# A change to a kernel

A Trainium2 kernel in Tile for eight cores. Each change is traced through the code before it is run; then its result is given, and at the end why.

## The inputs

From the reference program:

~~~python
kernel_name = 'mk_hybrid_d1_jaxref_r8_21788d'
~~~

The reference program's inputs, by name, type and shape, before any split over the cores:

~~~text
L0_attn_a_x: bfloat16 [2, 1024, 256]
L0_attn_a_wq: bfloat16 [256, 256]
L0_attn_a_wk: bfloat16 [256, 64]
L0_attn_a_wv: bfloat16 [256, 64]
L0_attn_a_wo: bfloat16 [256, 256]
L0_attn_b_Wq: bfloat16 [256, 256]
L0_attn_b_bq: bfloat16 [256]
L0_attn_b_Wk: bfloat16 [256, 256]
L0_attn_b_bk: bfloat16 [256]
L0_attn_b_Wv: bfloat16 [256, 256]
L0_attn_b_bv: bfloat16 [256]
L0_attn_b_Wo: bfloat16 [256, 256]
L0_attn_b_bo: bfloat16 [256]
L0_ffn_w_gate_up: bfloat16 [2048, 256]
L0_ffn_w_down: bfloat16 [256, 1024]
~~~

## The kernel

This version passes the check below.

~~~python
from itertools import chain
import ml_dtypes
import numpy as np
import concourse.bass as bass
import concourse.tile as tile
from concourse import mybir
BF = mybir.dt.bfloat16
F32 = mybir.dt.float32
F16 = mybir.dt.float16
ACTF = mybir.ActivationFunctionType
ALU = mybir.AluOpType
AX = mybir.AxisListType
NEG = -1.0e30
PARTS = ((0, 160), (160, 256))
NSUB = (2, 1)
SPLIT = PARTS[0][1] // 32
BANKS = ((tuple(range(5)),), ((0, 1, 2, 7), (3, 4, 5, 6)))
def pieces(part, bank):
    lo, hi = PARTS[part]
    out, off = [], 0
    for j in BANKS[part][bank]:
        q0 = max(lo, 32 * j)
        out.append((j, off, q0 - lo, hi - q0))
        off += hi - q0
    return out, off
def _f16(a):
    return np.ascontiguousarray(a).astype(np.float16)
def _tables():
    freq = 10000.0 ** (-(np.arange(4) * (2.0 / 8)))
    row = np.arange(128) % 32
    d, quad = row // 4, row % 4
    sign = np.where(d % 2 == 0, -1.0, 1.0)
    def tab(pos, is_b):
        ph = pos[None, :] * freq[d // 2][:, None]
        return np.where(is_b[:, None], sign[:, None] * np.sin(ph), np.cos(ph))
    tk = tab(np.arange(1024).astype(np.float64), quad % 2 == 1)
    percore = np.zeros((4, 128, 256))
    mask = np.zeros((4, 128, 288))
    kap = np.arange(128)
    tau = np.arange(128) % 32
    kb = 4 * (kap % 32) + kap // 32
    for i in range(4):
        percore[i] = tab(4.0 * np.arange(256) + i, quad >= 2)
        mask[i, :, 0:128] = np.where(kap[None] <= 4 * tau[:, None] + i, 0, NEG)
        mask[i, :, 128:256] = np.where(kb[None] <= 4 * tau[:, None] + i, 0, NEG)
        mask[i, :, 256:288] = tau[:, None] == np.arange(32)[None]
    return _f16(tk), _f16(percore), mask.astype(ml_dtypes.bfloat16)
TICK = (850, 610)
class Side:
    def __init__(self, gen):
        self.gen, self.wake, self.over = gen, 0, False
    def step(self, now):
        if not self.over and now >= self.wake:
            try:
                self.wake = now + (next(self.gen) or 0)
            except StopIteration:
                self.over = True
    def drain(self):
        while not self.over:
            self.step(self.wake)
def input_shard_spec():
    return {"L0_attn_a_x": ("core_a", None, None)}
def kernel(tc, ins, outs):
    _Kernel(tc, ins, outs).run()
class _Kernel:
    def __init__(self, tc, ins, outs):
        self.tc, self.nc, self.ins, self.out = tc, tc.nc, ins, outs[0]
    def run(self):
        tc, nc = self.tc, self.nc
        with (
            tc.sbuf_pool(name="const", bufs=1) as cp,
            tc.sbuf_pool(name="work", bufs=2) as wp,
            tc.psum_pool(name="ps", bufs=1) as pp,
            tc.tile_pool(name="dram", bufs=1, space=bass.MemoryType.DRAM) as dp,
            nc.allow_non_contiguous_dma(reason="small bias loads"),
        ):
            self.cp, self.wp, self.pp, self.dp = cp, wp, pp, dp
            self.loads()
            self.acc = pp.tile([128, 2, 256], F32, name="acc", tag="acc", bufs=1)
            nc.vector.memset(self.acc[:], 0.0)
            self.nacc = 0
            self.pend = []
            self.held = False
            self.bank = None
            self.ybusy = True
            with tc.manual_schedule(engines={mybir.EngineType.PE, mybir.EngineType.DVE, mybir.EngineType.Activation, mybir.EngineType.Pool}):
                self.body()
    def drive(self, main, part, *sides):
        for _ in main:
            self.now += TICK[part]
            for side in sides:
                side.step(self.now)
    def together(self, goal, *others):
        while not goal.over:
            self.now += 100
            for q in (goal, *others):
                q.step(self.now)
    def body(self):
        self.now = 0
        self.done_at = []
        proj = Side(self.project_a())
        proj.step(0)
        first = Side(chain(self.tail_a(0), self.project_b(0)))
        self.drive(self.attention_a(0), 0, proj, first)
        proj.drain()
        self.drive(self.attention_a(1), 1, first)
        self.flush()
        second = Side(self.tail_a(1))
        self.together(first, second)
        self.drive(self.attention_b(0), 0, second)
        self.flush()
        first = Side(self.tail_b(0))
        self.together(second, first)
        proj = Side(self.project_b(1))
        proj.step(self.now)
        self.drive(self.attention_b(1), 1, proj, first)
        self.flush()
        second = Side(self.tail_b(1))
        self.together(second, first)
        first.drain()
    def loads(self):
        nc, cp, ins = self.nc, self.cp, self.ins
        tk_np, pc_np, mk_np = _tables()
        mk_d = nc.inline_tensor(mk_np, "masks")
        tk_d = nc.inline_tensor(tk_np, "rope_k")
        pc_d = nc.inline_tensor(pc_np, "percore")
        id_d = nc.inline_tensor(_f16(np.eye(128)), "ident")
        idb_d = nc.inline_tensor(np.eye(128).astype(ml_dtypes.bfloat16), "identb")
        self.pid = nc.partition_id()
        self.i = i = self.pid % 4
        self.b = self.pid // 4
        x = ins["L0_attn_a_x"]
        self.x_all = cp.tile([128, 8, 256], BF, name="x_all")
        xv = x[0].rearrange("(j p) d -> p j d", p=128)
        self.w3 = cp.tile([128, 2, 384], BF, name="w3")
        self.xT = cp.tile([128, 2, 1024], BF, name="xT")
        self.tk = cp.tile([128, 1024], F16, name="tk")
        self.pc = cp.tile([128, 256], F16, name="pc")
        self.mk = cp.tile([128, 288], BF, name="mk")
        self.ident = cp.tile([128, 128], F16, name="ident")
        S = SPLIT
        nc.sync.dma_start(out=self.x_all[:, 0:S], in_=xv[:, 0:S])
        for k, (n, a, b) in enumerate((("wk", 256, 320), ("wq", 0, 256), ("wv", 320, 384))):
            nc.scalar.dma_start(out=self.w3[:, :, a:b], in_=ins["L0_attn_a_" + n].rearrange("(c p) n -> p c n", p=128))
        nc.sync.dma_start_transpose(out=self.xT[:, :, 0 : 128 * S], in_=x[0, 0 : 128 * S])
        self.identb = cp.tile([128, 128], BF, name="identb")
        nc.scalar.dma_start(out=self.identb[:], in_=idb_d[:])
        nc.scalar.dma_start(out=self.tk[:], in_=tk_d[:])
        nc.sync.dma_start(out=self.x_all[:, S:8], in_=xv[:, S:8])
        nc.sync.dma_start_transpose(out=self.xT[:, :, 128 * S :], in_=x[0, 128 * S :])
        nc.sync.dma_start(out=self.ident[:], in_=id_d[:])
        nc.gpsimd.dma_start(
            out=self.pc[:], in_=pc_d[bass.ds(i, 1)].rearrange("o p f -> (o p) f")
        )
        nc.gpsimd.dma_start(
            out=self.mk[:], in_=mk_d[bass.ds(i, 1)].rearrange("o p f -> (o p) f")
        )
        self.ones = cp.tile([128, 128], BF, name="ones")
        nc.vector.memset(self.ones[:], 1.0 / 256)
        self.eps = cp.tile([128, 1], F32, name="eps")
        nc.vector.memset(self.eps[:], 1e-5)
        self.half = cp.tile([128, 8], F32, name="half")
        nc.vector.memset(self.half[:], -0.5)
        self.vauga = cp.tile([128, 8, 8, 32], BF, name="vauga")
        nc.vector.memset(self.vauga[:, :, :, 8:32], 1.0)
        warm = self.pp.tile([128, 128], F32, name="warm", tag="s", bufs=3)
        for _ in range(60):
            nc.tensor.matmul(warm[:], self.ones[:], self.ones[:], start=True, stop=True)
        zero = self.zero = cp.tile([128, 1024], BF, name="zero")
        nc.gpsimd.memset(zero[:], 0.0)
        self.on = [cp.tile([128, 16, 32], F16, name=f"on{k}") for k in range(2)]
        self.bqk = cp.tile([128, 2, 4], BF, name="bqk")
        self.wox = cp.tile([128, 8, 256], BF, name="wox")
        for t in (self.wox, *self.on, self.bqk):
            nc.gpsimd.memset(t[:], 0.0)
        self.x_own = []
        self.x2 = [None, None]
        self.hG = [None, None]
        self.sent = [False, False]
        self.KTb = cp.tile([128, 4, 1024], F16, name="KTb")
        self.QTb = cp.tile([128, 4, 256], F16, name="QTb")
        self.hB = cp.tile([128, 2, 1024], F16, name="hB")
        self.OTb = cp.tile([128, 4, 256], F16, name="OTb")
        self.vaugb = cp.tile([128, 8, 16, 32], BF, name="vaugb")
        self.rs = cp.tile([128, 8], F32, name="rsx")
        wo = ins["L0_attn_a_wo"].rearrange("(L g s d) n -> L g d s n", L=2, g=4, s=4)
        for L in range(2):
            for g in range(4):
                nc.sync.dma_start(out=self.wox[32 * g : 32 * g + 8, 4 * L : 4 * L + 4], in_=wo[L, g])
        self.wgu = cp.tile([128, 2, 2048], BF, name="wgu")
        nc.sync.dma_start_transpose(out=self.wgu[:], in_=ins["L0_ffn_w_gate_up"][:])
        self.wd = cp.tile([128, 8, 256], BF, name="wd")
        nc.sync.dma_start_transpose(out=self.wd[:], in_=ins["L0_ffn_w_down"][:])
        self.wqb, self.wkb = (cp.tile([128, 2, 512], BF, name=n) for n in ("wqb", "wkb"))
        for w, dst in (("Wq", self.wqb), ("Wk", self.wkb)):
            pad = self.dp.tile([16, 32 * 256], BF, name="pad" + w)
            nc.sync.dma_start(out=pad[:].rearrange("h (c f) -> (h c) f", c=8), in_=zero[:, 0:1024])
            nc.sync.dma_start(
                out=pad[:, 0:4096], in_=ins["L0_attn_b_" + w].rearrange("(h d) n -> h (d n)", d=16)
            )
            nc.sync.dma_start_transpose(out=dst[:], in_=pad[:].rearrange("h (d n) -> (h d) n", n=256))
        self.wvb = cp.tile([128, 2, 256], BF, name="wvb")
        nc.sync.dma_start_transpose(out=self.wvb[:], in_=ins["L0_attn_b_Wv"][:])
        pad = self.dp.tile([256, 512], BF, name="padWo")
        nc.sync.dma_start(out=pad[:].rearrange("(p c) f -> p (c f)", p=128), in_=zero[:, 0:1024])
        nc.sync.dma_start(
            out=pad[:].rearrange("n (h r) -> n h r", r=32)[:, :, 0:16],
            in_=ins["L0_attn_b_Wo"].rearrange("n (h d) -> n h d", d=16),
        )
        self.wob = cp.tile([128, 4, 256], BF, name="wob")
        nc.sync.dma_start_transpose(out=self.wob[:], in_=pad[:])
        for k, n in enumerate(("bq", "bk")):
            bv = ins["L0_attn_b_" + n].rearrange("(t g d) -> g d t", t=4, g=4)
            for g in range(4):
                nc.sync.dma_start(out=self.bqk[32 * g : 32 * g + 16, k], in_=bv[g])
        self.bvo = cp.tile([128, 2, 256], BF, name="bvo")
        nc.sync.dma_start(out=self.bvo[:, 0], in_=ins["L0_attn_b_bv"][:].partition_broadcast(128))
        nc.sync.dma_start(out=self.bvo[:, 1], in_=ins["L0_attn_b_bo"][:].partition_broadcast(128))
    def ybank(self, shape, name):
        return self.pp.tile(shape, F32, name=name, tag="y", bufs=1)
    def slot(self, shape, dt=F32, name="s"):
        return self.pp.tile(shape, dt, name=name, tag="s", bufs=3)
    def ln_T(self, src, part, tag, dt, dst):
        nc, wp = self.nc, self.wp
        ns = NSUB[part]
        n = (PARTS[part][1] - PARTS[part][0]) // ns
        st = wp.tile([n, ns, 6], F32, name="st" + tag, bufs=1)
        mv = wp.tile([n, ns, 2], F32, name="mv" + tag, bufs=1)
        rs = wp.tile([n, ns], F32, name="rs" + tag, bufs=1)
        h = wp.tile([n, ns, 256], dt, name="h" + tag, bufs=1)
        for k in range(ns):
            nc.vector.bn_stats(st[:, k], src[:, k])
        for k in range(ns):
            nc.vector.bn_aggr(mv[:, k], st[:, k])
        nc.gpsimd.tensor_scalar(rs[:], mv[:, :, 1], 1e-5, None, ALU.add)
        nc.gpsimd.tensor_tensor(rs[:], rs[:], self.half[0:n, 0:ns], ALU.pow)
        yield 900 + 1200 * ns // 2 + 700
        for k in range(ns):
            nc.vector.tensor_scalar(
                h[:, k], src[:, k], mv[:, k, 0:1], rs[:, k : k + 1], ALU.subtract, ALU.mult
            )
        yield 350 * ns + 100
        ps = self.slot([128, 2, 1024], dt, "tp")
        for k in range(ns):
            for c in range(2):
                nc.tensor.transpose(
                    ps[:, c, n * k : n * k + n], h[:, k, 128 * c : 128 * c + 128], self.ident[0:n, 0:n]
                )
        yield 500
        nc.vector.tensor_copy(dst[:], ps[:, :, 0 : n * ns])
        yield 500
    def attend(self, part, T, hd, kt, qt, vaug, kv_of, ot, mask, scale):
        banks = BANKS[part]
        for t in range(T):
            half = self.nacc % 2
            self.nacc += 1
            for b in range(len(banks)):
                p = self.scores(part, t, b, kt, qt, mask, scale)
                self.pend.append((part, t, b, p, half, hd, vaug, kv_of, ot, b == len(banks) - 1))
                yield
                if len(self.pend) > 2:
                    self.pv(*self.pend.pop(0))
                yield
    def warm(self, n):
        for k in range(n):
            for g in range(4):
                nc = self.nc
                nc.tensor.matmul(
                    self.acc[32 * g : 32 * g + 32, k % 2, 160:256],
                    self.zero[:, 0:32],
                    self.zero[:, 0:96],
                    start=False,
                    stop=False,
                    skip_group_check=True,
                )
    def flush(self):
        while self.pend:
            self.pv(*self.pend.pop(0))
    def scores(self, part, t, b, kt, qt, mask, scale):
        nc, wp = self.nc, self.wp
        lo, hi = PARTS[part]
        pcs, W = pieces(part, b)
        ps = [self.slot([128, 2, 512]) for _ in range(2)]
        for heads in ((0, 1), (2, 3)) if self.held else ((0, 1, 2, 3),):
            for j, off, q0, w in pcs:
                diag = 32 * j >= lo
                for g in heads if diag else ():
                    nc.tensor.matmul(
                        ps[g // 2][:, g % 2, off : off + 32],
                        mask[32 * g : 32 * g + 32],
                        self.mk[32 * g : 32 * g + 32, 256:288],
                        start=True,
                        stop=False,
                        skip_group_check=True,
                    )
                for g in heads:
                    nc.tensor.matmul(
                        ps[g // 2][:, g % 2, off : off + w],
                        kt(g, t, j),
                        qt[32 * g : 32 * g + 32, t, lo + q0 : hi],
                        start=not diag,
                        stop=True,
                        skip_group_check=True,
                    )
        out = []
        for pair in range(2):
            p = wp.tile([128, 2, W], BF, name="p", tag=f"p{part}", bufs=8)
            nc.scalar.activation(p[:], ps[pair][:, :, 0:W], ACTF.Exp, scale=scale)
            out.append(p)
        return out
    def pv(self, part, t, b, p, half, hd, vaug, kv_of, ot, last):
        nc, wp = self.nc, self.wp
        lo, hi = PARTS[part]
        nq = hi - lo
        acc = self.acc[:, half]
        jl = hi // 32 - 1
        pcs, W = pieces(part, b)
        for j, off, q0, w in pcs:
            for g in range(4):
                nc.tensor.matmul(
                    acc[32 * g : 32 * g + 32, q0:nq],
                    vaug[:, j, kv_of(g, t)],
                    p[g // 2][:, g % 2, off : off + w],
                    start=(j == 0),
                    stop=(j == jl),
                    skip_group_check=True,
                )
        self.warm(1)
        if not last or t % 2 == 0:
            return
        nb = nq // 32
        tr = wp.tile([128, 2 * nb, 32], F32, name="tr", tag=f"tr{part}")
        for k in range(2):
            nc.vector.transpose(
                tr[:, nb * k : nb * k + nb].rearrange("p a b -> p (a b)"), self.acc[:, k, 0:nq]
            )
        rl = wp.tile([128, 2 * nb, 1], F32, name="rl", tag=f"rl{part}")
        nc.vector.reciprocal(rl[:], tr[:, :, hd : hd + 1])
        on = self.on[t // 2 % 2]
        nc.vector.tensor_tensor(
            on[:, 0 : 2 * nb, 0:hd], tr[:, :, 0:hd], rl[:].to_broadcast([128, 2 * nb, hd]), ALU.mult
        )
        for k in range(2):
            nc.vector.transpose(
                ot[:, t - 1 + k, lo:hi], on[:, nb * k : nb * k + nb].rearrange("p a b -> p (a b)")
            )
        self.done_at += [self.now] * 2
    def out_proj(self, part, T, first, ot, w):
        lo, hi = PARTS[part]
        ns = NSUB[part]
        n = (hi - lo) // ns
        y = None
        for t in range(T):
            while len(self.done_at) <= first + t:
                yield 0
            if self.now < self.done_at[first + t] + 1900:
                yield self.done_at[first + t] + 1900 - self.now
            if y is None:
                while self.ybusy:
                    yield 0
                self.ybusy = True
                y = self.pp.tile([n, ns, 256], F32, name="y", tag="y", bufs=1)
            for a in range(ns):
                self.nc.tensor.matmul(
                    y[:, a],
                    ot[:, t, lo + n * a : lo + n * a + n],
                    w[:, t],
                    start=(t == 0 and a == 0),
                    stop=(t == T - 1),
                    skip_group_check=True,
                )
        return y
    def norm_ffn(self, x, part, dst, tag):
        nc, wp, pp = self.nc, self.wp, self.pp
        ns = NSUB[part]
        nq = PARTS[part][1] - PARTS[part][0]
        n = nq // ns
        hT = wp.tile([128, 2, nq], F16, name="hT" + tag, bufs=1)
        yield from self.ln_T(x, part, tag, F16, hT)
        hm = wp.tile([128, 8, nq], BF, name="hm" + tag, bufs=1)
        nb = 512 // (2 * nq)
        while self.ybusy or self.held:
            yield 0
        self.ybusy = self.held = True
        y = pp.tile([n, ns, 256], F32, name="y", tag="y", bufs=1)
        def down(ms, me):
            for m in range(ms, me):
                for a in range(ns):
                    nc.tensor.matmul(
                        y[:, a],
                        hm[:, m, n * a : n * a + n],
                        self.wd[:, m],
                        start=(m == 0 and a == 0),
                        stop=(m == 7),
                        skip_group_check=True,
                    )
        ps = self.slot([128, 2, 512], F32, "gu")
        L = nb * nq
        def gate_up(st):
            v = ps[:, st % 2, 0 : 2 * L].rearrange("p (k m q) -> p k m q", k=2, m=nb)
            for mm in range(nb):
                m = nb * st + mm
                for k in range(2):
                    for c in range(2):
                        nc.tensor.matmul(
                            v[:, k, mm],
                            self.wgu[:, c, 1024 * k + 128 * m : 1024 * k + 128 * m + 128],
                            hT[:, c],
                            start=(c == 0),
                            stop=(c == 1),
                        )
        def tanh(st):
            th = wp.tile([128, L], F32, name="th", tag=f"th{part}")
            nc.scalar.activation(th[:], ps[:, st % 2, 0:L], ACTF.Tanh, scale=0.5)
            return th
        def gating(st, th):
            sg = wp.tile([128, L], F32, name="sg", tag=f"sg{part}")
            nc.vector.scalar_tensor_tensor(sg[:], th[:], 1.0, ps[:, st % 2, 0:L], ALU.add, ALU.mult)
            nc.vector.tensor_tensor(
                hm[:, nb * st : nb * st + nb].rearrange("p m q -> p (m q)"), sg[:], ps[:, st % 2, L : 2 * L], ALU.mult
            )
        NS = 8 // nb
        late = len(self.pend) > 0
        for st in range(0, NS + 1, 2):
            if st < NS:
                gate_up(st)
                if not late:
                    ths = [tanh(st)]
                gate_up(st + 1)
                if late:
                    yield 500
                    ths = [tanh(st)]
                ths.append(tanh(st + 1))
            if st > 0:
                down(nb * (st - 2), nb * st)
            if st < NS:
                yield 500
                gating(st, ths[0])
                gating(st + 1, ths[1])
                if st + 2 == NS:
                    self.held = False
            yield 500
        nc.vector.scalar_tensor_tensor(dst[:], y[:], 0.5, x[:], ALU.mult, ALU.add)
        self.ybusy = False
    def project_a(self):
        nc, cp, wp = self.nc, self.cp, self.wp
        x = self.ins["L0_attn_a_x"]
        cm = self.slot([128, 384])
        for c in range(2):
            nc.tensor.matmul(cm[:], self.ones[:], self.w3[:, c], start=(c == 0), stop=(c == 1))
        wck = cp.tile([128, 2, 128], F16, name="wck")
        wcq = cp.tile([128, 2, 256], F16, name="wcq")
        def stats(a, b):
            mv = wp.tile([128, b - a, 2], F32, name="mvx", tag=f"mvx{a}", bufs=1)
            st = wp.tile([128, b - a, 6], F32, name="stx", tag=f"stx{a}", bufs=1)
            for j in range(a, b + 1):
                if j < b:
                    nc.vector.bn_stats(st[:, j - a], self.x_all[:, j])
                if j > a:
                    nc.vector.bn_aggr(mv[:, j - a - 1], st[:, j - a - 1])
            return mv
        rs = self.rs
        tkr = cp.tile([128, 1024], F16, name="tkr")
        pcr = cp.tile([128, 256], F16, name="pcr")
        xTo = cp.tile([128, 2, 256], BF, name="xTo")
        def spread(a, b):
            rh = wp.tile([128, 2, b - a], BF, name="rh", tag=f"rh{a}", bufs=1)
            nc.vector.tensor_copy(rh[:, 0], rs[:, a:b])
            nc.vector.tensor_tensor(rh[:, 1], rs[:, a:b], rh[:, 0], ALU.subtract)
            bc = self.slot([128, 8, 128]) if a == 0 else self.ybank([128, 4, 128], "bc")
            for j in range(b - a):
                for h in range(2):
                    nc.tensor.matmul(
                        bc[:, j],
                        rh[:, h, j : j + 1].to_broadcast([128, 128]),
                        self.identb[:],
                        start=(h == 0),
                        stop=(h == 1),
                    )
            return bc[:, 0 : b - a].rearrange("p j f -> p (j f)")
        def tables(a, b, bcf):
            nc.vector.tensor_tensor(tkr[:, 128 * a : 128 * b], self.tk[:, 128 * a : 128 * b], bcf, ALU.mult)
            nc.vector.tensor_tensor(
                pcr[:, 32 * a : 32 * b], self.pc[:, 32 * a : 32 * b], self.owned(bcf), ALU.mult
            )
        mv0 = stats(0, SPLIT)
        nc.scalar.activation(rs[:, 0:SPLIT], mv0[:, :, 1], ACTF.Sqrt, bias=self.eps[:])
        nc.vector.reciprocal(rs[:, 0:SPLIT], rs[:, 0:SPLIT])
        bcf = spread(0, SPLIT)
        nc.vector.tensor_tensor(
            wck[:], self.w3[:, :, 256:], cm[:, 256:].unsqueeze(1).to_broadcast([128, 2, 128]), ALU.subtract
        )
        nc.vector.tensor_tensor(
            wcq[:], self.w3[:, :, 0:256], cm[:, 0:256].unsqueeze(1).to_broadcast([128, 2, 256]), ALU.subtract
        )
        tables(0, SPLIT, bcf)
        wkx = cp.tile([128, 2, 2, 4, 8, 4], F16, name="wkx")
        for c in range(2):
            o = wkx[:, c].rearrange("p L g d (r q) -> p (L g d) r q", r=2)
            w = wck[:, c, 0:64]
            nc.scalar.copy(o[:, :, :, 0], w.unsqueeze(2).to_broadcast([128, 64, 2]))
            oe = wkx[:, c].rearrange("p L g (e f) (r q) -> p (L g e) f r q", f=2, r=2)
            we = w.rearrange("p (e f) -> p e f", f=2)
            for f in range(2):
                nc.scalar.copy(oe[:, :, f, :, 1], we[:, :, 1 - f : 2 - f].to_broadcast([128, 32, 2]))
        wqx = cp.tile([128, 2, 2, 4, 4, 8, 4], F16, name="wqx")
        for s in range(4):
            o = wqx[:, :, :, s].rearrange("p c L g d q -> p (c L) g d q")
            w = wcq[:].rearrange("p c (L g s d) -> p (c L) g s d", L=2, g=4, s=4)[:, :, :, s]
            nc.gpsimd.tensor_copy(o[:, :, :, :, 0:2], w.unsqueeze(4).to_broadcast([128, 4, 4, 8, 2]))
            we = w.rearrange("p k g (e f) -> p k g e f", f=2)
            oe = o.rearrange("p k g (e f) q -> p k g e f q", f=2)
            for f in range(2):
                nc.gpsimd.tensor_copy(
                    oe[:, :, :, :, f, 2:4], we[:, :, :, :, 1 - f : 2 - f].to_broadcast([128, 4, 4, 4, 2])
                )
        n0 = PARTS[0][1]
        for c in range(2):
            nc.scalar.copy(xTo[:, c, 0:n0], self.owned(self.xT[:, c, 0 : 4 * n0]))
        KT = self.KTa = cp.tile([128, 2, 1024], F16, name="KTa")
        QT = self.QTa = cp.tile([128, 8, 256], F16, name="QTa")
        self.OTa = cp.tile([128, 8, 256], F16, name="OTa")
        def keys(L):
            ps = self.slot([128, 2, 512], F32, "kps")
            for n in range(2):
                for c in range(2):
                    nc.tensor.matmul(
                        ps[:, n, 0 : 2 * n0],
                        wkx[:, c, L].rearrange("p g d q -> p (g d q)"),
                        self.xT[:, c, 2 * n0 * n : 2 * n0 * n + 2 * n0],
                        start=(c == 0),
                        stop=(c == 1),
                    )
            nc.vector.tensor_tensor(
                KT[:, L, 0 : 4 * n0].rearrange("p (n w) -> p n w", n=2),
                ps[:, :, 0 : 2 * n0],
                tkr[:, 0 : 4 * n0].rearrange("p (n w) -> p n w", n=2),
                ALU.mult,
            )
        def queries(t0, n, part, ps):
            lo, hi = PARTS[part]
            nq = hi - lo
            nbk, m = (ps.shape[1], n // ps.shape[1])
            v = ps[:, :, 0 : m * nq].rearrange("p b (m q) -> p b m q", m=m)
            for k in range(n):
                L, s = divmod(t0 + k, 4)
                for c in range(2):
                    nc.tensor.matmul(
                        v[:, k // m, k % m],
                        wqx[:, c, L, s].rearrange("p g d q -> p (g d q)"),
                        xTo[:, c, lo:hi],
                        start=(c == 0),
                        stop=(c == 1),
                    )
            nc.vector.tensor_tensor(
                QT[:, t0 : t0 + n, lo:hi].rearrange("p (b m) q -> p b m q", b=nbk),
                v,
                pcr[:, lo:hi].unsqueeze(1).unsqueeze(1).to_broadcast([128, nbk, m, nq]),
                ALU.mult,
            )
        def values(a, b):
            vps = self.ybank([128, 8, 64], "vps")
            for j in range(a, b):
                for c in range(2):
                    nc.tensor.matmul(
                        vps[:, j],
                        self.xT[:, c, 128 * j : 128 * j + 128],
                        wck[:, c, 64:128],
                        start=(c == 0),
                        stop=(c == 1),
                    )
            nc.vector.tensor_tensor(
                self.vauga[:, a:b, :, 0:8],
                vps[:, a:b].rearrange("p j (k d) -> p j k d", d=8),
                rs[:, a:b].unsqueeze(2).unsqueeze(3).to_broadcast([128, b - a, 8, 8]),
                ALU.mult,
            )
        for part, (lo, hi) in enumerate(PARTS):
            ns = NSUB[part]
            n = (hi - lo) // ns
            t = cp.tile([n, ns, 256], BF, name=f"x_own{part}")
            xo = x.rearrange("o (t r) d -> (o r) t d", r=4)
            for a in range(ns):
                nc.gpsimd.dma_start(
                    out=t[:, a],
                    in_=xo[bass.ds(self.i, 1), lo + n * a : lo + n * a + n].rearrange("o t d -> (o t) d"),
                )
            self.x_own.append(t)
        nc.gpsimd.memset(self.vaugb[:, :, :, 16:32], 1.0)
        keys(0)
        queries(0, 2, 0, self.slot([128, 1, 512], F32, "qps"))
        yield 0
        values(0, SPLIT)
        yield 0
        queries(2, 2, 0, self.ybank([128, 1, 512], "qps"))
        yield 1300
        mv1 = stats(SPLIT, 8)
        yield 0
        self.held = True
        keys(1)
        yield 1300
        queries(4, 4, 0, self.slot([128, 2, 512], F32, "qps"))
        for c in range(2):
            nc.gpsimd.tensor_copy(xTo[:, c, n0:], self.owned(self.xT[:, c, 4 * n0 :]))
        nc.gpsimd.tensor_scalar(rs[:, SPLIT:], mv1[:, :, 1], 1e-5, None, ALU.add)
        nc.gpsimd.tensor_tensor(rs[:, SPLIT:], rs[:, SPLIT:], self.half[:, SPLIT:], ALU.pow)
        yield 1300
        self.held = False
        bcf = spread(SPLIT, 8)
        yield 0
        tables(SPLIT, 8, bcf)
        yield 1300
        values(SPLIT, 8)
        yield 1300
        self.ybusy = False
        self.held = True
        nk = 4 * (256 - n0)
        ps = self.slot([128, 2, 512], F32, "kps")
        for L in range(2):
            for c in range(2):
                nc.tensor.matmul(
                    ps[:, L, 0:nk],
                    wkx[:, c, L].rearrange("p g d q -> p (g d q)"),
                    self.xT[:, c, 4 * n0 :],
                    start=(c == 0),
                    stop=(c == 1),
                )
        nc.vector.tensor_tensor(
            KT[:, :, 4 * n0 :], ps[:, :, 0:nk], tkr[:, 4 * n0 :].unsqueeze(1).to_broadcast([128, 2, nk]), ALU.mult
        )
        yield 1300
        queries(0, 8, 1, self.slot([128, 2, 512], F32, "qps"))
        yield 1300
        self.held = False
    def owned(self, ap):
        return ap.rearrange("p (t r) -> p t r", r=4)[:, :, bass.ds(self.i, 1)].rearrange("p t o -> p (t o)")
    def attention_a(self, part):
        KT = self.KTa
        return self.attend(
            part, 8, 8,
            lambda g, t, j: KT[32 * g : 32 * g + 32, t // 4, 128 * j : 128 * j + 128],
            self.QTa, self.vauga, lambda g, t: 4 * (t // 4) + g, self.OTa,
            self.mk[:, 0:128], 8 ** -0.5,
        )
    def tail_a(self, part):
        nc, cp, wp = self.nc, self.cp, self.wp
        lo, hi = PARTS[part]
        nq, ns = hi - lo, NSUB[part]
        n = nq // ns
        y = yield from self.out_proj(part, 8, 8 * part, self.OTa, self.wox)
        x1 = cp.tile([n, ns, 256], F32, name=f"x1_{part}")
        nc.vector.tensor_tensor(x1[:], y[:], self.x_own[part][:], ALU.add)
        self.ybusy = False
        x2 = self.x2[part] = cp.tile([n, ns, 256], F32, name=f"x2_{part}")
        yield from self.norm_ffn(x1, part, x2, f"f1{part}")
        hT3 = cp.tile([128, 2, nq], F16, name=f"hT3_{part}")
        yield from self.ln_T(x2, part, f"l3{part}", F16, hT3)
        hG = cp.tile([128, 8, 2 * nq], F16, name=f"hG{part}")
        self.bcast(hG, hT3[:].rearrange("p c f -> p (c f)"), f"h{part}")
        self.hG[part] = hG
        self.sent[part] = True
        QT = self.QTb
        for t2 in range(2):
            ps = self.slot([128, 2, 512], F32, "qb")
            for k in range(2):
                t = 2 * t2 + k
                for c in range(2):
                    nc.tensor.matmul(
                        ps[:, k, 0:nq],
                        self.wqb[:, c, 128 * t : 128 * t + 128],
                        hT3[:, c],
                        start=(c == 0),
                        stop=(c == 1),
                    )
            nc.vector.tensor_tensor(
                QT[:, 2 * t2 : 2 * t2 + 2, lo:hi],
                ps[:, :, 0:nq],
                self.bqk[:, 0, 2 * t2 : 2 * t2 + 2].unsqueeze(2).to_broadcast([128, 2, nq]),
                ALU.add,
            )
    def project_b(self, part):
        nc = self.nc
        lo, hi = PARTS[part]
        if part == 0:
            yield 3800
        hG, KT, hB = self.hG[part], self.KTb, self.hB
        j0, j1 = lo // 32, hi // 32
        src = hG[:, bass.ds(self.b * 4, 4)].rearrange("p r (c j f) -> p r c j f", c=2, f=32)
        for c in range(2):
            nc.vector.tensor_copy(
                hB[:, c, 128 * j0 : 128 * j1].rearrange("p (j r f) -> p j r f", r=4, f=32),
                src[:, :, c].rearrange("p r j f -> p j r f"),
            )
        nk = 128 * (j1 - j0)
        w = nk // 2 if nk > 512 else nk
        def keys(t):
            ps = self.slot([128, 2, 512], F32, "kb")
            for m in range(nk // w):
                for c in range(2):
                    nc.tensor.matmul(
                        ps[:, m, 0:w],
                        self.wkb[:, c, 128 * t : 128 * t + 128],
                        hB[:, c, 128 * j0 + w * m : 128 * j0 + w * m + w],
                        start=(c == 0),
                        stop=(c == 1),
                    )
            o = KT[:, t, 128 * j0 : 128 * j1].rearrange("p (m w) -> p m w", w=w)
            if t % 2 == 0:
                nc.scalar.activation(o, ps[:, 0 : nk // w, 0:w], ACTF.Identity, bias=self.bqk[:, 1, t : t + 1])
            else:
                nc.vector.tensor_scalar(o, ps[:, 0 : nk // w, 0:w], self.bqk[:, 1, t : t + 1], None, ALU.add)
        def values(a, b):
            ps = self.slot([128, 4, 256], F32, "vb")
            for j in range(a, b):
                for c in range(2):
                    nc.tensor.matmul(
                        ps[:, j - a],
                        hB[:, c, 128 * j : 128 * j + 128],
                        self.wvb[:, c],
                        start=(c == 0),
                        stop=(c == 1),
                    )
            nc.vector.tensor_tensor(
                self.vaugb[:, a:b, :, 0:16],
                ps[:, 0 : b - a].rearrange("p k (h d) -> p k h d", d=16),
                self.bvo[:, 0].rearrange("p (h d) -> p h d", d=16).unsqueeze(1).to_broadcast([128, b - a, 16, 16]),
                ALU.add,
            )
        keys(0)
        yield
        if part == 0:
            values(0, 3)
            yield
            values(3, 5)
        else:
            values(5, 8)
        for t in range(1, 4):
            yield
            keys(t)
    def bcast(self, every, mine, stream):
        n = mine.shape[0]
        with self.tc.collective(
            replica_groups=[list(range(8))], shared_outs=[every[:]], sems=1, stream=stream
        ) as cc:
            (recv,) = cc.sems
            cc.remote_dma_broadcast_einops(every[:], mine, remote_sem=recv, repeat="R p f -> S p R f")
            cc.wait_inc(recv, 16, acquire=[every[:]])
    def attention_b(self, part):
        KT = self.KTb
        return self.attend(
            part, 4, 16,
            lambda g, t, j: KT[32 * g : 32 * g + 32, t, 128 * j : 128 * j + 128],
            self.QTb, self.vaugb, lambda g, t: 4 * t + g, self.OTb,
            self.mk[:, 128:256], 0.25,
        )
    def tail_b(self, part):
        nc, cp = self.nc, self.cp
        lo, hi = PARTS[part]
        nq, ns = hi - lo, NSUB[part]
        n = nq // ns
        y = yield from self.out_proj(part, 4, 16 + 4 * part, self.OTb, self.wob)
        x2b = cp.tile([n, ns, 256], F32, name=f"x2b{part}")
        nc.gpsimd.tensor_tensor(
            x2b[:], self.x2[part][:], self.bvo[0:n, 1].unsqueeze(1).to_broadcast([n, ns, 256]), ALU.add
        )
        x3 = cp.tile([n, ns, 256], F32, name=f"x3_{part}")
        nc.vector.tensor_tensor(x3[:], y[:], x2b[:], ALU.add)
        self.ybusy = False
        xo = cp.tile([n, ns, 256], BF, name=f"xo{part}")
        yield from self.norm_ffn(x3, part, xo, f"f2{part}")
        G = cp.tile([n, 8, ns * 256], BF, name=f"G{part}")
        self.bcast(G, xo[:].rearrange("p a d -> p (a d)"), f"o{part}")
        ov = self.out[:, 4 * lo : 4 * hi].rearrange("b (a p i) d -> b a p i d", a=ns, i=4)
        Gv = G[:].rearrange("p (b i) (a d) -> p b a i d", b=2, a=ns)
        for b in range(2):
            for a in range(ns):
                (nc.sync, nc.scalar)[(a + b) % 2 if ns == 1 else a].dma_start(out=ov[b, a], in_=Gv[:, b, a])
~~~

## The check

Each version is built for the chip and then run in the instruction-level simulator with its race detector on. The run must end, and the outputs must be finite and agree with the reference within bounds. A version can fail by a data race, a semaphore race, a deadlock, NaN or inf, wrong values, a read of memory that it has not written, or a refusal by the build. The simulator fills memory that was never written with NaN and refuses most reads of bytes that still belong to an earlier tile. Tile gives a tile its slot at its first write; tiles of one tag take their slots in the order in which the code first writes them, while other ready work may be reordered; a deadlock over slots is found when the kernel is built. The race detector takes semaphore waits and drains, with what follows from them, as order. Queue order serves between TensorE's matmuls and transposes, except in the row-tile case below; on another engine it does not order a compute instruction's write after an earlier compute instruction's read, whatever the distance. It also counts as data races, when nothing orders them, two engines on one PSUM bank and 32-partition quadrant, reads included; two matmuls from different row tiles of one tiling mode into one bank and quadrant; and two Pool instructions in which different Q7 cores both read or both write the same 16 partitions, the cores being counted from each operand's start partition. A wait on an engine's compute instruction covers its earlier compute instructions. Most reads of SBUF or PSUM bytes last written under another tensor's name are refused, padding included.

## Change 1, to the kernel above

~~~diff
--- before.py
+++ after.py
@@ -11,8 +11,8 @@
 ALU = mybir.AluOpType
 AX = mybir.AxisListType
 NEG = -1.0e30
-PARTS = ((0, 160), (160, 256))
-NSUB = (2, 1)
+PARTS = ((0, 160), (160, 256), (0, 256))
+NSUB = (2, 1, 2)
 SPLIT = PARTS[0][1] // 32
 BANKS = ((tuple(range(5)),), ((0, 1, 2, 7), (3, 4, 5, 6)))
 def pieces(part, bank):
@@ -100,24 +100,20 @@
         self.done_at = []
         proj = Side(self.project_a())
         proj.step(0)
-        first = Side(chain(self.tail_a(0), self.project_b(0)))
-        self.drive(self.attention_a(0), 0, proj, first)
+        self.drive(self.attention_a(0), 0, proj)
         proj.drain()
-        self.drive(self.attention_a(1), 1, first)
+        tail = Side(self.tail_a(2))
+        self.drive(self.attention_a(1), 1, tail)
         self.flush()
-        second = Side(self.tail_a(1))
-        self.together(first, second)
-        self.drive(self.attention_b(0), 0, second)
+        tail.drain()
+        proj = Side(self.project_b(2))
+        proj.step(self.now)
+        self.drive(self.attention_b(0), 0, proj)
+        proj.drain()
+        tail = Side(self.tail_b(2))
+        self.drive(self.attention_b(1), 1, tail)
         self.flush()
-        first = Side(self.tail_b(0))
-        self.together(second, first)
-        proj = Side(self.project_b(1))
-        proj.step(self.now)
-        self.drive(self.attention_b(1), 1, proj, first)
-        self.flush()
-        second = Side(self.tail_b(1))
-        self.together(second, first)
-        first.drain()
+        tail.drain()
     def loads(self):
         nc, cp, ins = self.nc, self.cp, self.ins
         tk_np, pc_np, mk_np = _tables()
@@ -173,10 +169,8 @@
         self.wox = cp.tile([128, 8, 256], BF, name="wox")
         for t in (self.wox, *self.on, self.bqk):
             nc.gpsimd.memset(t[:], 0.0)
-        self.x_own = []
-        self.x2 = [None, None]
-        self.hG = [None, None]
-        self.sent = [False, False]
+        self.x2 = [None] * 3
+        self.hG = [None] * 3
         self.KTb = cp.tile([128, 4, 1024], F16, name="KTb")
         self.QTb = cp.tile([128, 4, 256], F16, name="QTb")
         self.hB = cp.tile([128, 2, 1024], F16, name="hB")
@@ -240,6 +234,7 @@
                 h[:, k], src[:, k], mv[:, k, 0:1], rs[:, k : k + 1], ALU.subtract, ALU.mult
             )
         yield 350 * ns + 100
+        self.warm(6)
         ps = self.slot([128, 2, 1024], dt, "tp")
         for k in range(ns):
             for c in range(2):
@@ -575,7 +570,7 @@
                 rs[:, a:b].unsqueeze(2).unsqueeze(3).to_broadcast([128, b - a, 8, 8]),
                 ALU.mult,
             )
-        for part, (lo, hi) in enumerate(PARTS):
+        for part, (lo, hi) in list(enumerate(PARTS))[2:]:
             ns = NSUB[part]
             n = (hi - lo) // ns
             t = cp.tile([n, ns, 256], BF, name=f"x_own{part}")
@@ -585,7 +580,7 @@
                     out=t[:, a],
                     in_=xo[bass.ds(self.i, 1), lo + n * a : lo + n * a + n].rearrange("o t d -> (o t) d"),
                 )
-            self.x_own.append(t)
+            self.x_own = {part: t}
         nc.gpsimd.memset(self.vaugb[:, :, :, 16:32], 1.0)
         keys(0)
         queries(0, 2, 0, self.slot([128, 1, 512], F32, "qps"))
@@ -647,7 +642,7 @@
         lo, hi = PARTS[part]
         nq, ns = hi - lo, NSUB[part]
         n = nq // ns
-        y = yield from self.out_proj(part, 8, 8 * part, self.OTa, self.wox)
+        y = yield from self.out_proj(part, 8, 8, self.OTa, self.wox)
         x1 = cp.tile([n, ns, 256], F32, name=f"x1_{part}")
         nc.vector.tensor_tensor(x1[:], y[:], self.x_own[part][:], ALU.add)
         self.ybusy = False
@@ -658,7 +653,6 @@
         hG = cp.tile([128, 8, 2 * nq], F16, name=f"hG{part}")
         self.bcast(hG, hT3[:].rearrange("p c f -> p (c f)"), f"h{part}")
         self.hG[part] = hG
-        self.sent[part] = True
         QT = self.QTb
         for t2 in range(2):
             ps = self.slot([128, 2, 512], F32, "qb")
@@ -681,8 +675,6 @@
     def project_b(self, part):
         nc = self.nc
         lo, hi = PARTS[part]
-        if part == 0:
-            yield 3800
         hG, KT, hB = self.hG[part], self.KTb, self.hB
         j0, j1 = lo // 32, hi // 32
         src = hG[:, bass.ds(self.b * 4, 4)].rearrange("p r (c j f) -> p r c j f", c=2, f=32)
@@ -692,7 +684,7 @@
                 src[:, :, c].rearrange("p r j f -> p j r f"),
             )
         nk = 128 * (j1 - j0)
-        w = nk // 2 if nk > 512 else nk
+        w = nk // 2
         def keys(t):
             ps = self.slot([128, 2, 512], F32, "kb")
             for m in range(nk // w):
@@ -728,12 +720,9 @@
             )
         keys(0)
         yield
-        if part == 0:
-            values(0, 3)
-            yield
-            values(3, 5)
-        else:
-            values(5, 8)
+        values(0, 4)
+        yield
+        values(4, 8)
         for t in range(1, 4):
             yield
             keys(t)
@@ -758,7 +747,7 @@
         lo, hi = PARTS[part]
         nq, ns = hi - lo, NSUB[part]
         n = nq // ns
-        y = yield from self.out_proj(part, 4, 16 + 4 * part, self.OTb, self.wob)
+        y = yield from self.out_proj(part, 4, 20, self.OTb, self.wob)
         x2b = cp.tile([n, ns, 256], F32, name=f"x2b{part}")
         nc.gpsimd.tensor_tensor(
             x2b[:], self.x2[part][:], self.bvo[0:n, 1].unsqueeze(1).to_broadcast([n, ns, 256]), ALU.add
~~~

### Trace

1. The diff, hunk by hunk.
 - `PARTS` and `NSUB` gain a third entry, (0, 256) with 2 sub-blocks. `BANKS` keeps two.
 - `body` runs one `tail_a(2)`, one `project_b(2)` driven beside `attention_b(0)`, and one `tail_b(2)`.
 - `loads`: `x2` and `hG` become three-element lists; `x_own` and `sent` go.
 - `ln_T`: `self.warm(6)` writes `acc` before the `tp` slot.
 - `project_a`: only part 2's `x_own` is loaded, now held in a dict.
 - `tail_a`: `out_proj` starts at `done_at` index 8; `sent` goes.
 - `project_b`: the 3800 yield goes, `w = nk // 2`, and the values become (0,4) and (4,8).
 - `tail_b`: `out_proj` starts at index 20.

2. Shapes for part 2: ns = 2, n = 128, nq = 256. The tile `y` is [128, 2, 256] F32, 2048 B, one bank of tag `y`. In `norm_ffn`, nb = 512 // 512 = 1, L = 256 and NS = 8. Stage st fills `ps[:, st % 2, 0:512]`, one full bank, with k = 0 in columns 0 to 255 and k = 1 in 256 to 511. Each pair c = 0, 1 finishes before the next `start`, so the bit clearing harms nothing. The loop takes st = 0, 2, 4, 6, 8; `held` clears at st = 6, and `down` covers m = 0 to 7. These fit.

3. SBUF growth: `hG2` is 8·512·2 = 8192 B, equal to the old 5120 + 3072. `G2` is 8192 B against an earlier 8192 + 4096. No space question arises.

4. Could `self.warm(6)` damage an accumulation in `acc`? It writes zeros with `start=False` to columns 160:256 of each half. Results occupy 0:160 (part 0) or 0:96 (part 1). The Trainium skill's PSUM page says a matmul without `first_mm` sets bits only on the columns it writes, and clears none, so a group open in 0:160 keeps its bits. `zero` and `acc` are memset beforehand. The DVE transposes read the same bank, but Tile orders same-bank accesses of one tensor. K is 128, so no row tiles are mixed. Harmless.

5. Can `out_proj` read `OTa` too early? Heads of part 0 append `done_at` entries 0 to 7 and heads of part 1 entries 8 to 15. Waiting for 8 + t means part 1's head t is normalised, and part 0's head t came earlier. In layer b, entries 16 to 19 and 20 to 23 follow the same scheme, so 20 + t is right.

6. Could a drain spin at trace time? `tail.drain()` runs after `flush`, so every `done_at` entry exists. The 1900 test is an `if`, so it yields once. `project_a` is drained before the tail is made, leaving `ybusy` and `held` false. The tail clears `ybusy` after `x1` and after `norm_ffn`. No spin.

7. `project_b(2)` shapes: nk = 1024, w = 512, two banks per `kb` slot. `values(0, 4)` uses `[128, 4, 256]` F32, 4 KiB, all four places. The `hB` copy takes j = 0 to 7 from `hG` with 2·8·32 = 512 columns per rank. `QTb` is filled for columns 0:256 by the tail, already drained.

8. Are the keys written before the scores read them? `scores` reads `KT[32 * g : 32 * g + 32, t, ...]`, where `KTb` is a const tile with no memset. Its only writer is `keys(t)`. In `drive`, `main` advances first, then `side.step`. Each bare `yield` gives wake = now, so every step advances the side by one yield.

9. Steps of `project_b(2)`:
 - step 1 (`proj.step(self.now)`): hB copies, `keys(0)`;
 - step 2: `values(0, 4)`;
 - step 3: `values(4, 8)`, then the loop's first `yield`;
 - step 4: `keys(1)`; step 5: `keys(2)`; step 6: `keys(3)`.

 `attention_b(0)` has `len(banks)` = 1, so `attend` yields twice per head. Thus `scores(t)` is traced after 1 + 2t side steps.

10. By hand. t = 0: one step done, `keys(0)` exists. The first yield gives step 2 and the second gives step 3. t = 1: three steps are done, and `scores` traces reads of `KT[:, 1, 0:160 keys' blocks]`, in full j = 0 to 4, columns 0 to 639. `keys(1)` comes only at step 4, after this head's first yield. t = 2: five steps, `keys(2)` present. t = 3: seven, all present. Only head group t = 1 is early.

11. Does anything earlier fill those bytes? In the old body, `project_b(0)` was chained in `first` and completed by `self.together(first, second)` before `attention_b(0)`. The later `project_b(1)` ran beside a part with two banks, hence four yields per head, and had only one `values` step, so `keys(1)` came at step 3 of five. The new body loses both margins. Tile derives dependencies from trace order, so `keys(1)` becomes a write after the read, and nothing makes the matmul wait for it. The matmul for t = 1 therefore reads `KTb` bytes never written.

12. Remaining places. `vaugb` is read by `pv` only once `len(self.pend) > 2`, which is after both `values` calls. `tail_b(2)`: `ov` splits 1024 rows into 2·128·4, matching `G` of [128, 8, 512], and `x2[2]` is set. `x_own[2]` is written by two DMAs before `x1`. These stand.

13. Forecast: the fault is fixed by the trace order and holds on every schedule. The t = 1 score matmuls of `attention_b(0)` read keys before their only writer, in memory still filled with NaN. The first failure is the read of unwritten bytes; NaN in the exponentials would be its consequence.

Verdict before the run: it reads memory that it has not written, or goes out of bounds (chance of passing: 4 in 100).

### Result

The version read memory that it had not written, or went out of bounds.

~~~text
concourse.bass_interp.WorkerFailure: Worker process crashed during simulation: 1 (exit code 1), 2 (exit code 1), 3 (exit code 1), 4 (exit code 1), 5 (exit code 1), 6 (exit code 1), 7 (exit code 1), 8 (exit code 1)
Worker 1 raised RuntimeError: Attempt to read data for sbuf tensor KTb_211 (id: 23) accessed memory that's uninitialized
(The other workers' errors are in this exception's `raised`, and on stderr.)
~~~

## Trying a fix

Steps 9 and 10 found it: the message's "KTb_211" is the `KTb` tile, read uninitialized by `scores` for t = 1 before `keys(1)`. The repair must trace `keys(1)` before `scores` for t = 1; running each `keys(t)` ahead of its `yield` supplies that, by the third side step.

~~~diff
--- before.py
+++ after.py
@@ -725,6 +725,6 @@
         values(4, 8)
         for t in range(1, 4):
+            keys(t)
             yield
-            keys(t)
     def bcast(self, every, mine, stream):
         n = mine.shape[0]
~~~

`keys(1)`, `keys(2)` and `keys(3)` now fall in side steps 3, 4 and 5, while `scores(t)` follows 1 + 2t steps, so each head finds its keys written. Both `values` calls still precede the first `pv`. No tile is added, and each `kb` slot is read within the call that fills it, so slot order holds. The remaining risk is a later fault in the 128-row tail or broadcast that this one hid. Chance of passing: 88 in 100.

The patched version passed the check.

The run confirms that the patch cures the fault; the patched version was not run on a chip. All three later `keys` calls move one side step earlier, where only `keys(1)` was late. What goes is the yield between `values(4, 8)` and `keys(1)`, which now form one block. A second `proj.step` before `drive` would also serve by the count. No hunk of the change was tested alone.

## Why change 1 failed

The rule comes from the code and the message: Tile takes dependencies in trace order, so a read traced before a write of its bytes does not wait for that write, and the simulator refuses most reads of bytes never written, this one included. Before the change, `together(first, second)` finished `project_b(0)` before `attention_b(0)` was traced.

A chip would be harmed too: by the code the keys are not there when read, so the score matmuls for t = 1 would use stale bytes (not run).

The trace in hindsight. Steps 9 and 10 decided it, by counting side steps against `attend` yields, and their counts hold. Step 11's old margin also recounts: four yields per head, with `keys(1)` at step 3 where five are done before head t = 1.

The message settles that the unwritten tensor is `KTb`, as step 8 suspected, but names no instruction. The patched version, which differs only in when keys are traced, settles the doubts closed in steps 4 to 7 and 12 for the simulator: the warm writes, the `done_at` indices, the drains, `vaugb` and the output views.

To carry over. When a producer generator is moved to run beside its consumer, or gains a step before a write, count its steps against the consumer's yields for each head and check that each write is traced before the first read that needs its bytes.
